# A change to a kernel

A Trainium2 kernel in raw Bass. Each change is traced through the code before it is run; then its result is given, and at the end why.

## The inputs

From the reference program:

~~~python
kernel_name = 'mk_prb_d1_jaxref_r4_2dd148'
~~~

The reference program's inputs, by name, type and shape:

~~~text
L0_attn_x: float32 [4, 1024, 256]
L0_attn_Wq: float32 [256, 256]
L0_attn_bq: float32 [256]
L0_attn_Wk: float32 [256, 256]
L0_attn_bk: float32 [256]
L0_attn_Wv: float32 [256, 256]
L0_attn_bv: float32 [256]
L0_attn_Wo: float32 [256, 256]
L0_attn_bo: float32 [256]
L0_ffn_router_w: float32 [16, 256]
L0_ffn_router_b: float32 [16]
L0_ffn_w1: float32 [1024, 256]
L0_ffn_b1: float32 [1024]
L0_ffn_w2: float32 [256, 1024]
L0_ffn_b2: float32 [256]
~~~

## The kernel

This version passes the check below. Parts that the changes do not touch are left out, as marked.

~~~python
from contextlib import ExitStack
import numpy as np
import concourse.bass as bass
from concourse import mybir
F32 = mybir.dt.float32
BF16 = mybir.dt.bfloat16
I32 = mybir.dt.int32
ALU = mybir.AluOpType
ACT = mybir.ActivationFunctionType
AX = mybir.AxisListType
P = 128
B, T, D = 4, 1024, 256
H, HD = 16, 16
F, NBLK, TOPK = 1024, 16, 4
NT = T // P
KB = D // P
FB = F // P
GH = 4
NG = H // GH
GROUPS = B * NG
HALF = 512
QTR = 256
VW = HD + 1
OW = 32
NTERM = 6
NPIECE = 3
KROWS = NTERM * HD
SROWS = KROWS + NPIECE
Q_PIECE = (0, 1, 2, 0, 1, 0)
K_PIECE = (0, 0, 0, 1, 1, 2)
BIG = 1e30
LOWEST = -3e38
EPS = 1e-5
SCALE = 1.0 / float(HD) ** 0.5
RSQRT_MAGIC = float(0x5F3759DF)
NEWTON = 4
LN_STEPS = 2 * NT + 3 + 3 * NEWTON
UNITS = [(c, j) for c in range(2) for j in range(NT) if j * P < (c + 1) * HALF]
NU = len(UNITS)
MAXU = [(3, 0, 512), (2, 0, 384), (1, 0, 256), (0, 0, 128), (4, 0, 512), (5, 0, 512), (6, 0, 512), (7, 0, 512),
        (7, 1, 512), (6, 1, 384), (5, 1, 256), (4, 1, 128)]
HALF_OF = [i // 4 for i, c, w in MAXU]
S_SLOTS, M_SLOTS, P_SLOTS, STACKS = 3, 3, 4, 3
RUN = 3
AHEAD = NU * GH + 8
STACK_INC = 16 * 2
PIECES_INC = 16 * 2 * NTERM
def chain(b, r):
    return b * 4 + r - 1
def diagonal(c, j):
    return j * P >= c * HALF
def hid(b, q, *blocks):
    return [("hid", b, q, m) for m in blocks]
def ffn(b, *tiles):
    return [("ffn", b, t, part) for t in tiles for part in range(2)]
def proj(b, *halves):
    return [("proj", b, r, c) for r, c in halves]
def xnT_of(b, *pairs):
    return [("xnT", b, u) for u in pairs]
def values_of(b, *tiles):
    return [("v", b, t) for t in tiles]
def out_of(b, *pairs):
    return [("out", b, u) for u in pairs]
def yT_of(b):
    return [("yT", b, u) for u in range(4)]
COST = {"hid": 2 * 4 * QTR + QTR, "ffn": FB // 2 * 4 * D, "proj": KB * 4 * HALF, "v": KB * 4 * (D + NBLK),
        "xnT": 4 * 2 * P, "unselT": NT * P, "yT": 4 * 2 * P, "out": 4 * 4 * D, "oT": 4 * 2 * P, "maxT": P}
ON_S = ("xnT", "proj", "v", "hid", "yT")
FIRST = (xnT_of(0, 0, 1, 2, 3) + proj(0, (0, 0), (0, 1), (1, 0), (1, 1)) + values_of(0, *range(NT))
         + proj(0, (2, 0), (2, 1), (3, 0), (3, 1)) + [("unselT", 0)] + hid(0, 0, *range(FB)))
def after(k, works):
    return [(k, what) for what in works]
def turned_maxima():
    return [(n * NU * GH + (NU * GH + 5 if half else 16 + (16 if n else 4)), n, half) for n in range(GROUPS)
            for half in range(2)]
def turned_o(n):
    at = {(8, 1): [("oT", n, 0)]}
    if n:
        at[2, 1] = [("oT", n - 1, 1)]
    return at
def group_work(b, g):
    more = b + 1 < B
    w = []
    if g == 0:
        if b:
            w += after(0, [("unselT", b)] + hid(b, 0, 0, 1, 2)) + after(4, yT_of(b - 1))
            w += after(5, out_of(b - 1, 0, 1) + hid(b, 0, 3) + out_of(b - 1, 2, 3) + hid(b, 0, 4, 5, 6, 7))
        else:
            w += after(0, ffn(b, 3) + hid(b, 2, *range(FB)) + ffn(b, 4))
        if more:
            w += after(8 if b else 9, xnT_of(b + 1, 0, 1, 2, 3) + proj(b + 1, (0, 0), (0, 1)))
    elif g == 1:
        if more:
            w += after(0, proj(b + 1, (1, 0)))
        if b:
            w += after(2, ffn(b, 0))
        if more:
            w += after(3, proj(b + 1, (1, 1)))
        if b:
            w += after(4, ffn(b, 1) + hid(b, 1, *range(FB)) + ffn(b, 2))
        else:
            w += after(4, ffn(b, 5) + hid(b, 3, 0, 1, 2, 3, 4, 5))
        if more:
            w += after(9, proj(b + 1, (2, 0)))
    elif g == 2:
        if more:
            w += after(0, proj(b + 1, (2, 1)))
        if b:
            w += after(1, ffn(b, 3) + hid(b, 2, 0, 1))
        else:
            w += after(1, hid(b, 3, 6, 7))
        if more:
            w += after(4, proj(b + 1, (3, 0))) + after(5, proj(b + 1, (3, 1)))
        if b:
            w += after(6, hid(b, 2, 2, 3, 4, 5, 6, 7) + ffn(b, 4, 5))
        else:
            w += after(7, ffn(b, 6))
    else:
        if more:
            w += after(0, values_of(b + 1, *range(NT)))
        if b:
            w += after(0, hid(b, 3, *range(FB)) + ffn(b, 6, 7))
        else:
            w += after(6, ffn(b, 7))
    return w
def width(k):
    c, j = UNITS[k]
    return (c + 1) * HALF - max(c * HALF, j * P)
READ_M = {"ffn": 800, "oT": 1250, "maxT": 500, "unselT": 1500, "out": 1450}
READ_S = {"hid": 900, "xnT": 1250, "proj": 1400, "v": 850, "yT": 1400}
def arrange():
    steps = []
    clock, m_read, s_read = 0, [0] * M_SLOTS, [0] * S_SLOTS
    maxima = [("max", n, j) for n in range(GROUPS) for j in range(NU * GH)]
    scored, maxed, summed = 0, 0, 0
    placed, to_turn, turned = {}, turned_maxima(), []
    def to_vector(columns, reads):
        nonlocal clock
        clock = max(clock, m_read[-M_SLOTS]) + columns
        m_read.append(max(m_read[-1], clock + 400) + reads)
    def to_scalar(columns, reads):
        nonlocal clock
        clock = max(clock, s_read[-S_SLOTS]) + columns
        s_read.append(max(s_read[-1], clock + 400) + reads)
    def do_max():
        nonlocal maxed
        what = maxima[maxed]
        w = MAXU[what[2] // GH][2]
        steps.append(what)
        maxed += 1
        to_vector(w, 5 * w // 2 + 290)
        placed[maxed] = m_read[-1] + 24000
    def do_score(n, k, h):
        nonlocal scored
        steps.append(("score", n, k, h))
        scored += 1
        w = width(k)
        to_scalar(w + (P if diagonal(*UNITS[k]) else 0), 11 * w // 5 + 60)
    def do_run():
        nonlocal summed, clock
        clock = max(clock, s_read[-1]) + 500
        for u in range(summed, summed + RUN):
            steps.append(("pv", u))
            clock += 4 * width(u % NU)
        summed += RUN
    def do_work(works):
        nonlocal clock
        what = works.pop(0)
        steps.append(what)
        if what[0] == "ffn":
            clock = max(clock, m_read[-M_SLOTS + 1]) + COST["ffn"]
            if maxed < len(maxima):
                do_max()
            steps.append(works.pop(0))
            to_vector(COST["ffn"], READ_M["ffn"])
            return 2 * COST["ffn"]
        if what[0] in ON_S:
            to_scalar(COST[what[0]], READ_S[what[0]])
        else:
            to_vector(COST[what[0]], READ_M[what[0]])
        return COST[what[0]]
    def turn_ready():
        count, n, half = to_turn[0] if to_turn else (0, GROUPS, 0)
        return n < GROUPS and (maxed >= count or maxed == len(maxima) and scored >= (GROUPS - 1) * NU * GH + 6)
    def do_turn():
        work = to_turn.pop(0)
        do_work([("maxT",) + work[1:]])
        turned.append(work[1:])
    def max_ready():
        return maxed < len(maxima) and maxed < scored + AHEAD and m_read[-M_SLOTS] <= clock
    def score_ready(n, k):
        if k in (0, 4) and ((n, k // 4) not in turned or placed[n * NU * GH + (48 if k else 16)] > clock):
            return False
        return s_read[-S_SLOTS] <= clock
    works = ffn(0, 0, 1) + hid(0, 1, *range(FB)) + ffn(0, 2)
    while maxed < 16 or not score_ready(0, 0):
        if turn_ready():
            do_turn()
        elif max_ready():
            do_max()
        elif works:
            do_work(works)
        else:
            clock += 50
    for n in range(GROUPS):
        later, pinned = group_work(n // NG, n % NG), turned_o(n)
        total, done = sum(COST[what[0]] for what in works + [what for _, what in later]), 0
        for i in range(NU * GH):
            k, h = i // GH, i % GH
            while later and later[0][0] <= k:
                works.append(later.pop(0)[1])
            while True:
                last_run = summed + RUN - 1
                share = total * (i + 1) / (NU * GH)
                run_ready = scored >= (last_run + 1) * GH
                due = n * NU + k >= last_run + 2 or n * NU + k >= summed + P_SLOTS
                if turn_ready():
                    do_turn()
                elif run_ready and (due or s_read[-1] <= clock):
                    do_run()
                elif max_ready():
                    do_max()
                elif works and done + COST[works[0][0]] / 2 <= share:
                    done += do_work(works)
                elif score_ready(n, k):
                    do_score(n, k, h)
                    break
                elif works and done < share + 8000:
                    done += do_work(works)
                else:
                    clock += 50
            for what in pinned.get((k, h), []):
                do_work([what])
        while works:
            do_work(works)
    do_run()
    return steps
STEPS = arrange()
NORMALISED = {0: 1, 3: 2, 7: 3}
TURNED = {}
_last = 0
for _what in STEPS:
    if _what[0] == "score":
        _last = (_what[1] * NU + _what[2]) * GH + _what[3]
    elif _what[0] == "proj" and _what[3] == 1:
        _at = _last + 3
        TURNED[_at // GH // NU, _at // GH % NU, _at % GH] = _what[1:3]
LAST = ([("oT", GROUPS - 1, 1)] + yT_of(B - 1) + out_of(B - 1, 0, 1, 2, 3))
ORDER = FIRST + STEPS + LAST
S_ORDER = [what for what in ORDER if what[0] in ON_S + ("score",)]
M_ORDER = [what[:3] for what in ORDER
           if what[0] not in ON_S + ("score", "pv") and (what[0] != "ffn" or what[3] == 1)]
S_COUNT = {what: n + 1 for n, what in enumerate(S_ORDER)}
M_COUNT = {what: n + 1 for n, what in enumerate(M_ORDER)}
class Ring:
    def __init__(self, order, slots):
        self.order, self.slots, self.n = order, slots, 0
    def take(self, *what):
        assert self.order[self.n] == what, (self.order[self.n], what)
        self.n += 1
        return (self.n - 1) % self.slots, self.n - 1
    def end(self):
        assert self.n == len(self.order)
def block_kernel(nc, x, wqT, bq, wkT, bk, wvT, bv, woT, bo, rwT, rb, w1T, b1, w2T, b2,
                 cos_c, sin_c, ident_c, identb_c, tri_c, sel_c, term_scratch, max_scratch, out):
    with ExitStack() as ctx:
        def sb(name, shape, dt=F32):
            return ctx.enter_context(nc.sbuf_tensor(name, shape, dt))
        def sem(name):
            return ctx.enter_context(nc.semaphore(name))
        s_bank = ctx.enter_context(nc.psum_tensor("s_bank", [P, S_SLOTS, HALF], F32))
        m_bank = ctx.enter_context(nc.psum_tensor("m_bank", [P, M_SLOTS, HALF], F32))
        o_bank = ctx.enter_context(nc.psum_tensor("o_bank", [P, 2, HALF], F32))
        x_sb = sb("x_sb", [P, NT, D])
        xnT = sb("xnT", [P, 2, KB, T])
        acc = sb("acc", [P, NT, D])
        wq_sb = sb("wq_sb", [P, KB, D])
        wk_sb = sb("wk_sb", [P, KB, D])
        wv_sb = sb("wv_sb", [P, KB, D + NBLK])
        wo_sb = sb("wo_sb", [P, KB, D])
        w1_sb = sb("w1_sb", [P, KB, F])
        w2_sb = sb("w2_sb", [P, FB, D])
        bqk_sb = sb("bqk_sb", [P, 2, KB])
        bv_sb = sb("bv_sb", [P, KB])
        rb_sb = sb("rb_sb", [P, NBLK])
        bo_sb = sb("bo_sb", [P, D])
        b1_sb = sb("b1_sb", [P, FB])
        cos_sb = sb("cos_sb", [P, T])
        sin_sb = sb("sin_sb", [P, T])
        ident = sb("ident", [P, P])
        identb = sb("identb", [P, P], BF16)
        tri = sb("tri", [P, HALF], BF16)
        tri_k = tri[:, HALF - P:HALF]
        sel = sb("sel", [P, FB, P], BF16)
        pieces = sb("pieces", [P, 2, NPIECE, T], BF16)
        q_st = sb("q_st", [P, STACKS, GH, T], BF16)
        k_st = sb("k_st", [P, STACKS, GH, T], BF16)
        v_sb = sb("v_sb", [P, 2, NT, H, VW])
        probs = sb("probs", [P, P_SLOTS, GH, HALF])
        hT = sb("hT", [P, FB, QTR])
        rope_sb = sb("rope_sb", [P, 2, 2, T])
        yT = rope_sb[:, 0]
        oT = sb("oT", [P, HALF])
        y_sb = sb("y_sb", [P, NT, D])
        b2_sb = y_sb[:, 0, :]
        unsel = sb("unsel", [P, NT, NBLK], BF16)
        unselT = sb("unselT", [P, T], BF16)
        logits = sb("logits", [P, NT, NBLK + TOPK])
        raw_logits = sb("raw_logits", [P, NT, NBLK])
        marked = sb("marked", [P, NT, NBLK + TOPK])
        top8 = sb("top8", [P, NT, 8])
        top4 = sb("top4", [P, NT, 8])
        part_max = sb("part_max", [P, GH, 4])
        row_max = sb("row_max", [P, 2, 2, GH, 4])
        max_neg = sb("max_neg", [P, GH * 4])
        max_rest = sb("max_rest", [P, GH * 4])
        max_pc = sb("max_pc", [P, 2, NPIECE, GH * 4], BF16)
        max_pcT = sb("max_pcT", [NPIECE * GH * 4, 2, P], BF16)
        recip = sb("recip", [P, 2, 4, GH])
        stats = sb("stats", [P, NT, 6])
        mv = sb("mv", [P, NT, 2])
        rstd = sb("rstd", [P, NT])
        var = sb("var", [P, NT])
        guess = sb("guess", [P, NT], I32)
        square = sb("square", [P, NT])
        x_in = sem("x_in")
        x_half_in = sem("x_half_in")
        acc_in = [sem("acc_in0"), sem("acc_in1")]
        ident_in = sem("ident_in")
        bqk_in = sem("bqk_in")
        bias_in = sem("bias_in")
        wqk_in, wv_in, w1_in, w2_in, wo_in = (sem(n) for n in ("wqk_in", "wv_in", "w1_in", "w2_in", "wo_in"))
        mask_in = sem("mask_in")
        rope_in = sem("rope_in")
        ones_set = sem("ones_set")
        pad_set = sem("pad_set")
        ln_step = sem("ln_step")
        xn_ready = sem("xn_ready")
        acc_ready = [sem("acc_ready0"), sem("acc_ready1")]
        s_fill = sem("s_fill")
        s_out = sem("s_out")
        m_fill = sem("m_fill")
        m_out = sem("m_out")
        dve_step = sem("dve_step")
        first_rope, first_high, first_rest, first_mid, first_low = (
            sem(n) for n in ("first_rope", "first_high", "first_rest", "first_mid", "first_low"))
        turned = sem("turned")
        rotated = sem("rotated")
        roped = sem("roped")
        high_done = sem("high_done")
        rest_done = sem("rest_done")
        mid_done = sem("mid_done")
        low_done = sem("low_done")
        pieces_out = [sem("pieces_out0"), sem("pieces_out1")]
        stacked = [sem(f"stacked{i}") for i in range(STACKS)]
        unsel_ready = sem("unsel_ready")
        max_step = sem("max_step")
        max_pcs = sem("max_pcs")
        max_out = [sem("max_out0"), sem("max_out1")]
        max_rows = [sem("max_rows0"), sem("max_rows1")]
        pv_done = sem("pv_done")
        o_out = sem("o_out")
        stored = [sem("stored0"), sem("stored1")]
        x_rows = x.rearrange("(b t p) d -> b p t d", p=P, t=NT)
        out_rows = out.rearrange("(b t p) d -> b p t d", p=P, t=NT)
        def rope_pair(r):
            return rope_sb[:, r % 2, 0, :], rope_sb[:, r % 2, 1, :]
        block = ctx.enter_context(nc.Block())
        @block.sync
        def _(sp):
            for h in range(2):
                t = slice(h * NT // 2, (h + 1) * NT // 2)
                sp.dma_start(x_sb[:, t, :], x_rows[0][:, t, :]).then_inc((x_half_in, x_in)[h], 16)
            sp.dma_start(ident[:], ident_c).then_inc(ident_in, 16)
            sp.dma_start(wq_sb[:], wqT.rearrange("(k p) n -> p k n", p=P)).then_inc(wqk_in, 16)
            sp.dma_start(wk_sb[:], wkT.rearrange("(k p) n -> p k n", p=P)).then_inc(wqk_in, 16)
            sp.dma_start(bqk_sb[:, 0, :], bq).then_inc(bqk_in, 16)
            sp.dma_start(bqk_sb[:, 1, :], bk).then_inc(bqk_in, 16)
            sp.dma_start(cos_sb[:], cos_c).then_inc(rope_in, 16)
            sp.dma_start(sin_sb[:], sin_c).then_inc(rope_in, 16)
            sp.dma_start(wv_sb[:, :, 0:D], wvT.rearrange("(k p) n -> p k n", p=P)).then_inc(wv_in, 16)
            sp.dma_start(wv_sb[:, :, D:D + NBLK], rwT.rearrange("(k p) n -> p k n", p=P)).then_inc(wv_in, 16)
            sp.dma_start(rb_sb[:], rb.partition_broadcast(P)).then_inc(bias_in, 16)
# ... lines 384 to 393 left out
            def load_acc(b, h):
                if b:
                    sp.wait_ge(stored[h], b * 16)
                t = slice(h * NT // 2, (h + 1) * NT // 2)
                sp.dma_start(acc[:, t, :], x_rows[b][:, t, :]).then_inc(acc_in[h], 16)
            def load_x(b):
                sp.wait_ge(s_out, S_COUNT["xnT", b - 1, NT // 2 - 1])
                sp.dma_start(x_sb[:], x_rows[b]).then_inc(x_in, 16)
            def store_out(b, h):
                sp.wait_ge(m_out, M_COUNT["out", b, 2 * h + 1])
                t = slice(h * NT // 2, (h + 1) * NT // 2)
                sp.dma_start(out_rows[b, :, t, :], acc[:, t, :]).then_inc(stored[h], 16)
            def store_pieces(b, r):
                for piece, done in enumerate((high_done, mid_done, low_done)):
                    if b == 0 and r < 2:
                        sp.wait_ge((first_high, first_mid, first_low)[piece], 2 * r + 2)
                    else:
                        sp.wait_ge(done, chain(b, r))
                    for t in range(NTERM):
                        if (Q_PIECE, K_PIECE)[r % 2][t] == piece:
                            sp.dma_start(term_scratch[b % 2, r, :, t], pieces[:, r % 2, piece, :]).then_inc(
                                pieces_out[r // 2], 16)
            def load_stacks(n):
                if n >= GROUPS:
                    return
                b, g = n // NG, n % NG
                mb, at = g // 2, n % STACKS
                sp.wait_ge(pieces_out[mb], (b + 1) * PIECES_INC)
                if n >= STACKS:
                    sp.wait_ge(s_out, S_COUNT["score", n - STACKS, NU - 1, GH - 1])
                for qk, stack in enumerate((q_st, k_st)):
                    heads = term_scratch[b % 2, 2 * mb + qk, (g % 2) * GH:(g % 2 + 1) * GH]
                    sp.dma_start(stack[0:KROWS, at], heads.rearrange("c t d n -> (t d) c n")).then_inc(stacked[at], 16)
            def place_maxima(n, half):
                if n >= GROUPS:
                    return
                sp.wait_ge(m_out, M_COUNT["maxT", n, half])
                if n:
                    sp.wait_ge(max_rows[half], n * 16)
                sp.dma_start(max_scratch[half], max_pcT[:, half, :]).then_inc(max_out[half], 16)
                sp.wait_ge(max_out[half], (n + 1) * 16)
                sp.dma_start(q_st[KROWS:SROWS, n % STACKS, :, half * HALF:(half + 1) * HALF],
                             max_scratch[half].rearrange("(k c i) m -> k c (i m)", k=NPIECE, c=GH)).then_inc(
                                 max_rows[half], 16)
            load_acc(0, 0)
            load_acc(0, 1)
            load_x(1)
            store_pieces(0, 0)
            store_pieces(0, 1)
            load_stacks(0)
            load_stacks(1)
            store_pieces(0, 2)
            place_maxima(0, 0)
            store_pieces(0, 3)
            for b in range(B):
                n = b * NG
                more = b + 1 < B
                place_maxima(n, 1)
                load_stacks(n + 2)
                place_maxima(n + 1, 0)
                if b:
                    store_out(b - 1, 0)
                    load_acc(b, 0)
                    store_out(b - 1, 1)
                    load_acc(b, 1)
                if b + 2 < B:
                    load_x(b + 2)
                place_maxima(n + 1, 1)
                load_stacks(n + 3)
                if more:
                    store_pieces(b + 1, 0)
                place_maxima(n + 2, 0)
                if more:
                    store_pieces(b + 1, 1)
                place_maxima(n + 2, 1)
                if more:
                    load_stacks(n + 4)
                place_maxima(n + 3, 0)
                if more:
                    store_pieces(b + 1, 2)
                place_maxima(n + 3, 1)
                if more:
                    load_stacks(n + 5)
                    store_pieces(b + 1, 3)
                    place_maxima(n + 4, 0)
            for h in range(2):
                store_out(B - 1, h)
            for h in range(2):
                sp.wait_ge(stored[h], B * 16)
        @block.gpsimd
        def _(pool):
            def turn(b, r):
                y, y2 = rope_pair(r)
                pool.wait_ge(turned, chain(b, r))
                nc.gpsimd.tensor_tensor(y2, y2, sin_sb[:], ALU.mult).then_inc(rotated, 1)
                nc.gpsimd.tensor_tensor(y, y, cos_sb[:], ALU.mult).then_inc(rotated, 1)
            def low_piece(b, r):
                pool.wait_ge(mid_done, chain(b, r))
                _, y2 = rope_pair(r)
                nc.gpsimd.tensor_tensor(pieces[:, r % 2, 2, :], y2, pieces[:, r % 2, 1, :],
                                        ALU.subtract).then_inc(low_done, 1)
            def rotate_and_split(b, r):
                y, y2 = rope_pair(r)
                high, mid, low = (pieces[:, r % 2, piece, :] for piece in range(NPIECE))
                turn(b, r)
                pool.wait_ge(rotated, chain(b, r) * 2)
                nc.gpsimd.tensor_tensor(y, y, y2, ALU.add).then_inc(roped, 1)
                pool.wait_ge(roped, chain(b, r))
                if r >= 2:
                    pool.wait_ge(pieces_out[0], (b + 1) * PIECES_INC)
                else:
                    pool.wait_ge(pieces_out[1], b * PIECES_INC)
                nc.gpsimd.tensor_copy(high, y).then_inc(high_done, 1)
                pool.wait_ge(high_done, chain(b, r))
                nc.gpsimd.tensor_tensor(y2, y, high, ALU.subtract).then_inc(rest_done, 1)
                pool.wait_ge(rest_done, chain(b, r))
                nc.gpsimd.tensor_copy(mid, y2).then_inc(mid_done, 1)
                low_piece(b, r)
            def normalise_x(b):
                pool.wait_ge(ln_step, (b + 1) * LN_STEPS)
                for t in range(NT):
                    nc.gpsimd.tensor_scalar(x_sb[:, t, :], x_sb[:, t, :], mv[:, t, 0:1], rstd[:, t:t + 1],
                                            ALU.subtract, ALU.mult).then_inc(xn_ready, 1)
            def split_maxima(n, half):
                if n >= GROUPS:
                    return
                pool.wait_ge(m_out, M_COUNT["max", n, (NU if half else 4) * GH - 1])
                if n:
                    pool.wait_ge(m_out, M_COUNT["maxT", n - 1, half])
                top = row_max[:, n % 2, half].rearrange("p h i -> p (h i)")
                done = 8 * n + 4 * half
                nc.gpsimd.tensor_scalar(max_neg[:], top, -1.0, None, ALU.mult).then_inc(max_step, 1)
                pool.wait_ge(max_step, done + 1)
                nc.gpsimd.tensor_copy(max_pc[:, half, 0, :], max_neg[:]).then_inc(max_step, 1)
                pool.wait_ge(max_step, done + 2)
                nc.gpsimd.tensor_tensor(max_rest[:], max_neg[:], max_pc[:, half, 0, :],
                                        ALU.subtract).then_inc(max_step, 1)
                pool.wait_ge(max_step, done + 3)
                nc.gpsimd.tensor_copy(max_pc[:, half, 1, :], max_rest[:]).then_inc(max_step, 1)
                pool.wait_ge(max_step, done + 4)
                nc.gpsimd.tensor_tensor(max_pc[:, half, 2, :], max_rest[:], max_pc[:, half, 1, :],
                                        ALU.subtract).then_inc(max_pcs, 1)
            def add_biases(b, h):
                t = slice(h * NT // 2, (h + 1) * NT // 2)
                pool.wait_ge(acc_in[h], b * 16 + 16)
                nc.gpsimd.tensor_tensor(acc[:, t, :], acc[:, t, :], bo_sb[:, None, :].broadcast_to([P, NT // 2, D]),
                                        ALU.add).then_inc(acc_ready[h], 1)
            nc.gpsimd.memset(unselT[:], 0.0).then_inc(ones_set, 1)
            nc.gpsimd.memset(v_sb[:, :, :, :, HD:VW], 1.0).then_inc(ones_set, 1)
            pool.wait_ge(xn_ready, NT)
            pool.wait_ge(ones_set, 2)
            nc.gpsimd.memset(k_st[KROWS:P, :, :, :], 1.0).then_inc(ones_set, 1)
            pool.wait_ge(ones_set, 3)
            pool.wait_ge(first_low, 4)
            pool.wait_ge(bias_in, 16 * 5)
            nc.gpsimd.tensor_tensor(bo_sb[:], bo_sb[:], b2_sb, ALU.add).then_inc(ones_set, 1)
            pool.wait_ge(ones_set, 4)
            add_biases(0, 0)
            add_biases(0, 1)
            pool.wait_ge(rope_in, 32)
            rotate_and_split(0, 2)
            split_maxima(0, 0)
            rotate_and_split(0, 3)
            for b in range(B):
                n = b * NG
                more = b + 1 < B
                split_maxima(n, 1)
                if b == 0:
                    normalise_x(1)
                split_maxima(n + 1, 0)
                split_maxima(n + 1, 1)
                if b:
                    add_biases(b, 0)
                    add_biases(b, 1)
                if more:
                    rotate_and_split(b + 1, 0)
                split_maxima(n + 2, 0)
                if more:
                    rotate_and_split(b + 1, 1)
                split_maxima(n + 2, 1)
                if more:
                    rotate_and_split(b + 1, 2)
                split_maxima(n + 3, 0)
                if more:
                    rotate_and_split(b + 1, 3)
                split_maxima(n + 3, 1)
                split_maxima(n + 4, 0)
                if b + 2 < B:
                    normalise_x(b + 2)
        @block.scalar
        def _(act):
            ring = Ring(S_ORDER, S_SLOTS)
            def filled(*what):
                slot, n = ring.take(*what)
                act.wait_ge(s_fill, n + 1)
                return s_bank[:, slot, :]
            def first_high_piece(r, c):
                half = slice(c * HALF, (c + 1) * HALF)
                y, _ = rope_pair(r)
                act.wait_ge(first_rope, 2 * r + c + 1)
                nc.scalar.activation(pieces[:, r, 0, half], y[:, half], ACT.Copy).then_inc(first_high, 1)
            def first_mid_piece(r, c):
                half = slice(c * HALF, (c + 1) * HALF)
                _, y2 = rope_pair(r)
                act.wait_ge(first_rest, 2 * r + c + 1)
                nc.scalar.activation(pieces[:, r, 1, half], y2[:, half], ACT.Copy).then_inc(first_mid, 1)
            def take_xnT(b, u):
                t = slice(2 * u * P, 2 * (u + 1) * P)
                bank = filled("xnT", b, u)
                nc.scalar.activation(xnT[:, b % 2, :, t], bank.rearrange("p (k n) -> p k n", k=KB),
                                     ACT.Copy).then_inc(s_out, 1)
            def take_projection(b, r, c):
                mb, qk = r // 2, r % 2
                y, _ = rope_pair(r)
                bank = filled("proj", b, r, c)
                if c == 0 and (b or r >= 2):
                    if b or r >= 4:
                        act.wait_ge(low_done, chain(b, r - 2))
                    else:
                        act.wait_ge(first_low, 2 * r - 2)
                nc.scalar.activation(y[:, c * HALF:(c + 1) * HALF], bank, ACT.Identity,
                                     bias=bqk_sb[:, qk, mb:mb + 1]).then_inc(s_out, 1)
            def take_v(b, t):
                bank = filled("v", b, t)
                nc.scalar.activation(v_sb[:, b % 2, t, :, 0:HD], bank[:, 0:D].rearrange("p (h d) -> p h d", h=H),
                                     ACT.Copy)
                nc.scalar.activation(raw_logits[:, t, :], bank[:, D:D + NBLK], ACT.Copy).then_inc(s_out, 1)
            def hidden(b, q, m):
                if m == 0 and (b or q):
                    act.wait_ge(m_fill, M_COUNT[("ffn", b, 2 * q - 1) if q else ("ffn", b - 1, NT - 1)])
                nc.scalar.activation(hT[:, m, :], filled("hid", b, q, m)[:, 0:QTR], ACT.Relu,
                                     bias=b1_sb[:, m:m + 1]).then_inc(s_out, 1)
            def take_yT(b, u):
                kb, h = u // 2, u % 2
                if b and u == 0:
                    act.wait_ge(m_fill, M_COUNT["out", b - 1, 3])
                if u == 0:
                    act.wait_ge(low_done, chain(min(b + 1, B - 1), 2))
                nc.scalar.activation(yT[:, kb, h * HALF:(h + 1) * HALF], filled("yT", b, u), ACT.Identity,
                                     bias=bv_sb[:, kb:kb + 1]).then_inc(s_out, 1)
            def take_o(n, c):
                act.wait_ge(pv_done, n * NU + (2 * RUN if c == 0 else NU))
                if n or c:
                    act.wait_ge(m_fill, M_COUNT[("oT", n, 0) if c else ("oT", n - 1, 1)])
                nc.scalar.activation(oT[:], o_bank[:, c, :], ACT.Copy).then_inc(o_out, 1)
            def exp(n, k, h):
                c, j = UNITS[k]
                w = (c + 1) * HALF - max(c * HALF, j * P)
                u = n * NU + k
                if h == 0 and u >= P_SLOTS:
                    act.wait_ge(pv_done, u - P_SLOTS + 1)
                nc.scalar.activation(probs[:, u % P_SLOTS, h, 0:w], filled("score", n, k, h)[:, 0:w], ACT.Exp,
                                     scale=SCALE).then_inc(s_out, 1)
            def take(what):
                if what[0] == "xnT":
                    take_xnT(*what[1:])
                elif what[0] == "proj":
                    take_projection(*what[1:])
                elif what[0] == "v":
                    take_v(*what[1:])
                elif what[0] == "hid":
                    hidden(*what[1:])
                elif what[0] == "yT":
                    take_yT(*what[1:])
            act.wait_ge(bqk_in, 32)
            for what in FIRST:
                if what == ("v", 0, 0):
                    act.wait_ge(ones_set, 2)
                if what == ("hid", 0, 0, 0):
                    act.wait_ge(bias_in, 16 * 5)
                take(what)
                if what == ("proj", 0, 0, 1):
                    first_high_piece(0, 0)
                if what == ("proj", 0, 1, 0):
                    first_high_piece(0, 1)
                if what == ("v", 0, 0):
                    first_mid_piece(0, 0)
                if what == ("v", 0, 2):
                    first_high_piece(1, 0)
                if what == ("v", 0, 3):
                    first_mid_piece(0, 1)
                if what == ("v", 0, 5):
                    first_high_piece(1, 1)
                if what == ("v", 0, 6):
                    first_mid_piece(1, 0)
                if what == ("v", 0, 7):
                    first_mid_piece(1, 1)
            for what in STEPS:
                if what[0] == "score":
                    n, k, h = what[1:]
                    exp(n, k, h)
                    if n and (k, h) == (1, 0):
                        take_o(n - 1, 1)
                    if (k, h) == (7, 0):
                        take_o(n, 0)
                else:
                    take(what)
            take_o(GROUPS - 1, 1)
            for what in LAST:
                take(what)
            ring.end()
        @block.tensor
        def _(pe):
            sring, mring = Ring(S_ORDER, S_SLOTS), Ring(M_ORDER, M_SLOTS)
            def s_free(*what):
                slot, n = sring.take(*what)
                if n >= S_SLOTS:
                    pe.wait_ge(s_out, n - S_SLOTS + 1)
                return s_bank[:, slot, :]
            def m_free(*what):
                slot, n = mring.take(*what)
                if n >= M_SLOTS:
                    pe.wait_ge(m_out, n - M_SLOTS + 1)
                return m_bank[:, slot, :]
            def turn_x(b, u):
                pe.wait_ge(xn_ready, b * NT + 2 * u + 2)
                bank = s_free("xnT", b, u)
                for k in range(KB):
                    for i in range(2):
                        at = (2 * k + i) * P
                        last = nc.tensor.transpose(bank[:, at:at + P], x_sb[:, 2 * u + i, k * P:(k + 1) * P], ident[:])
                last.then_inc(s_fill, 1)
            def project(b, r, c):
                mb, w = r // 2, (wq_sb, wk_sb)[r % 2]
                if r == 0:
                    pe.wait_ge(s_out, S_COUNT["xnT", b, NT // 2 - 1])
                bank = s_free("proj", b, r, c)
                for k in range(KB):
                    last = nc.tensor.matmul(bank, w[:, k, mb * P:(mb + 1) * P],
                                            xnT[:, b % 2, k, c * HALF:(c + 1) * HALF],
                                            start=(k == 0), stop=(k == KB - 1))
                last.then_inc(s_fill, 1)
            def values(b, t):
                bank = s_free("v", b, t)
                for k in range(KB):
                    last = nc.tensor.matmul(bank[:, 0:D + NBLK], xnT[:, b % 2, k, t * P:(t + 1) * P], wv_sb[:, k, :],
                                            start=(k == 0), stop=(k == KB - 1))
                last.then_inc(s_fill, 1)
            def turn_unselected(b):
                pe.wait_ge(unsel_ready, b + 1)
                bank = m_free("unselT", b)
                for t in range(NT):
                    last = nc.tensor.transpose(bank.bitcast(BF16)[0:NBLK, t * P:(t + 1) * P], unsel[:, t, :], identb[:])
                last.then_inc(m_fill, 1)
            def hidden(b, q, m):
                bank = s_free("hid", b, q, m)
                tokens = slice(q * QTR, (q + 1) * QTR)
                for k in range(KB):
                    nc.tensor.matmul(bank[:, 0:QTR], w1_sb[:, k, m * P:(m + 1) * P], xnT[:, b % 2, k, tokens],
                                     start=(k == 0), stop=False)
                if q == 0 and m == 0:
                    pe.wait_ge(m_out, M_COUNT["unselT", b])
                nc.tensor.matmul(bank[:, 0:QTR], sel[:, m, :], unselT[:, tokens], start=False,
                                 stop=True).then_inc(s_fill, 1)
            def ffn_tile(b, t, part):
                if part == 0:
                    n = M_COUNT["ffn", b, t] - 1
                    bank = m_bank[:, n % M_SLOTS, :]
                    if n >= M_SLOTS:
                        pe.wait_ge(m_out, n - M_SLOTS + 1)
                else:
                    bank = m_bank[:, mring.take("ffn", b, t)[0], :]
                for m in range(part * FB // 2, (part + 1) * FB // 2):
                    if t % 2 == 0:
# ... lines 758 to 762 left out
            def max_unit(n, k, h):
                at = n % STACKS
                if k == 0 and h == 0:
                    pe.wait_ge(stacked[at], (n // STACKS + 1) * STACK_INC)
                i, c, w = MAXU[k]
                bank = m_free("max", n, k * GH + h)
                nc.tensor.matmul(bank[:, 0:w], q_st[0:KROWS, at, h, i * P:(i + 1) * P],
                                 k_st[0:KROWS, at, h, c * HALF:c * HALF + w], start=True, stop=True).then_inc(m_fill, 1)
            def turn_maxima(n, half):
                pe.wait_ge(max_pcs, 2 * n + half + 1)
                bank = m_free("maxT", n, half)
                nc.tensor.transpose(bank.bitcast(BF16)[0:NPIECE * GH * 4, 0:P],
                                    max_pc[:, half].rearrange("p k r -> p (k r)"), identb[:]).then_inc(m_fill, 1)
            def turn_o(n, c):
                pe.wait_ge(o_out, 2 * n + c + 1)
                bank = m_free("oT", n, c)
                for t in range(4):
                    last = nc.tensor.transpose(bank[:, t * P:(t + 1) * P], oT[:, t * P:(t + 1) * P], ident[:])
                last.then_inc(m_fill, 1)
            def turn_y(b, u):
                kb, h = u // 2, u % 2
                if u == 0:
                    pe.wait_ge(m_out, M_COUNT["oT", b * NG + NG - 1, 1])
                bank = s_free("yT", b, u)
                for t in range(4):
                    last = nc.tensor.transpose(bank[:, t * P:(t + 1) * P], y_sb[:, 4 * h + t, kb * P:(kb + 1) * P],
                                               ident[:])
                last.then_inc(s_fill, 1)
            def out_tiles(b, u):
                if u == 0:
                    pe.wait_ge(s_out, S_COUNT["yT", b, 3])
                bank = m_free("out", b, u)
                for i in range(2):
                    t = 2 * u + i
                    for k in range(KB):
                        last = nc.tensor.matmul(bank[:, i * D:(i + 1) * D], yT[:, k, t * P:(t + 1) * P],
                                                wo_sb[:, k, :], start=(k == 0), stop=(k == KB - 1))
                last.then_inc(m_fill, 1)
            def score(n, k, h):
# ... lines 802 to 804 left out
                w = (c + 1) * HALF - q0
                if j == 0 and h == 0:
                    pe.wait_ge(max_rows[c], (n + 1) * 16)
                bank = s_free("score", n, k, h)
                last = nc.tensor.matmul(bank[:, 0:w], k_st[0:SROWS, at, h, j * P:(j + 1) * P],
                                        q_st[0:SROWS, at, h, q0:q0 + w], start=True, stop=not diagonal(c, j))
                if diagonal(c, j):
                    last = nc.tensor.matmul(bank[:, 0:P], tri_k, identb[:], start=False, stop=True)
                last.then_inc(s_fill, 1)
            def pv(u):
                n, k = u // NU, u % NU
                b, g = n // NG, n % NG
                c, j = UNITS[k]
                q0 = max(c * HALF, j * P) - c * HALF
                pe.wait_ge(s_out, S_COUNT["score", n, k, GH - 1])
                if j == 0 and n:
                    pe.wait_ge(o_out, 2 * n - 1 + c)
                for h in range(GH):
# ... lines 823 to 826 left out
            def work(what):
# ... lines 828 to 835 left out
                elif what[0] == "hid":
                    hidden(*what[1:])
                elif what[0] == "ffn":
                    ffn_tile(*what[1:])
                elif what[0] == "maxT":
# ... lines 841 to 860 left out
            for what in STEPS:
                if what == ("ffn", 0, 0, 0):
                    pe.wait_ge(w2_in, 16)
                if what == ("pv", 0):
# ... lines 865 to 869 left out
                elif what[0] == "pv":
                    pv(what[1])
                else:
                    work(what)
            for what in LAST:
# ... lines 875 to 878 left out
        def _(dve):
            ring = Ring(M_ORDER, M_SLOTS)
            ln_steps = [0]
            steps = [0]
            def filled(*what):
                slot, n = ring.take(*what)
                dve.wait_ge(m_fill, n + 1)
                return m_bank[:, slot, :]
            def link(ins):
                steps[0] += 1
                ins.then_inc(dve_step, 1)
                dve.wait_ge(dve_step, steps[0])
            def ln_link(ins):
                ln_steps[0] += 1
                ins.then_inc(ln_step, 1)
                dve.wait_ge(ln_step, ln_steps[0])
            def ln_stats(b, *tiles):
                for t in tiles:
                    if b == 0 and t == 0:
                        dve.wait_ge(x_half_in, 16)
                    elif t == (0 if b else NT // 2):
                        dve.wait_ge(x_in, b * 16 + 16)
                    ln_steps[0] += 1
                    nc.vector.bn_stats(stats[:, t, :], x_sb[:, t, :]).then_inc(ln_step, 1)
            def ln_variance():
                dve.wait_ge(ln_step, ln_steps[0])
                for t in range(NT):
                    ln_steps[0] += 1
                    nc.vector.bn_aggr(mv[:, t, :], stats[:, t, :]).then_inc(ln_step, 1)
                dve.wait_ge(ln_step, ln_steps[0])
                ln_link(nc.vector.tensor_scalar(var[:], mv[:, :, 1], EPS, None, ALU.add))
            def ln_guess():
                ln_link(nc.vector.tensor_scalar(guess[:], var[:].bitcast(I32), 1, None, ALU.logical_shift_right))
                ln_link(nc.vector.tensor_scalar(rstd[:].bitcast(I32), guess[:], -1.0, RSQRT_MAGIC, ALU.mult, ALU.add))
            def ln_newton():
                ln_link(nc.vector.tensor_tensor(square[:], rstd[:], rstd[:], ALU.mult))
                ln_link(nc.vector.scalar_tensor_tensor(square[:], square[:], -0.5, var[:], ALU.mult, ALU.mult))
                ln_link(nc.vector.scalar_tensor_tensor(rstd[:], square[:], 1.5, rstd[:], ALU.add, ALU.mult))
            def ln_factors():
                ln_variance()
                ln_guess()
                for _ in range(NEWTON):
                    ln_newton()
            def ln_part(b, k, h):
                if k < 2:
                    ln_stats(b, 4 * k + h)
                elif (k, h) == (2, 0):
                    ln_variance()
                elif (k, h) == (2, 2):
                    ln_guess()
                elif 3 <= k < 3 + NEWTON and h == 1:
                    ln_newton()
            def ln_apply(*tiles):
                for t in tiles:
                    nc.vector.tensor_scalar(x_sb[:, t, :], x_sb[:, t, :], mv[:, t, 0:1], rstd[:, t:t + 1],
                                            ALU.subtract, ALU.mult).then_inc(xn_ready, 1)
            def turn_halves(b, r):
                y, y2 = rope_pair(r)
                if b:
                    dve.wait_ge(low_done, chain(b, r - 2))
                dve.wait_ge(s_out, S_COUNT["proj", b, r, 1])
                nc.vector.stream_shuffle(y2, y, [p ^ (HD // 2) for p in range(32)]).then_inc(turned, 1)
            def first_rotation(r, c):
                half = slice(c * HALF, (c + 1) * HALF)
                y, y2 = (x[:, half] for x in rope_pair(r))
                dve.wait_ge(s_out, S_COUNT["proj", 0, r, c])
                link(nc.vector.stream_shuffle(y2, y, [p ^ (HD // 2) for p in range(32)]))
                nc.vector.tensor_tensor(y2, y2, sin_sb[:, half], ALU.mult)
                link(nc.vector.tensor_tensor(y, y, cos_sb[:, half], ALU.mult))
                nc.vector.tensor_tensor(y, y, y2, ALU.add).then_inc(first_rope, 1)
            def first_remainder(r, c):
                half = slice(c * HALF, (c + 1) * HALF)
                y, y2 = (x[:, half] for x in rope_pair(r))
                dve.wait_ge(first_high, 2 * r + c + 1)
                nc.vector.tensor_tensor(y2, y, pieces[:, r, 0, half], ALU.subtract).then_inc(first_rest, 1)
            def first_low_piece(r, c):
                half = slice(c * HALF, (c + 1) * HALF)
                _, y2 = rope_pair(r)
                dve.wait_ge(first_mid, 2 * r + c + 1)
                nc.vector.tensor_tensor(pieces[:, r, 2, half], y2[:, half], pieces[:, r, 1, half],
                                        ALU.subtract).then_inc(first_low, 1)
            def route_logits(b):
                dve.wait_ge(s_out, S_COUNT["v", b, NT - 1])
                link(nc.vector.tensor_tensor(logits[:, :, 0:NBLK], raw_logits[:],
                                             rb_sb[:, None, :].broadcast_to([P, NT, NBLK]), ALU.add))
                for t in range(NT):
                    last = nc.vector.max(top8[:, t, :], logits[:, t, 0:NBLK])
                link(last)
            def route_top():
                link(nc.vector.tensor_copy(top4[:, :, 0:TOPK], top8[:, :, 0:TOPK]))
                for t in range(NT):
                    last = nc.vector.match_replace(marked[:, t, :], top4[:, t, :], logits[:, t, :], -LOWEST)
                link(last)
                nc.vector.tensor_tensor(unsel[:], marked[:, :, 0:NBLK], logits[:, :, 0:NBLK],
                                        ALU.is_equal).then_inc(unsel_ready, 1)
            def take_unselected(b):
                bank = filled("unselT", b)
                if b == 0:
                    dve.wait_ge(ones_set, 1)
                nc.vector.tensor_copy(unselT[0:NBLK, :], bank.bitcast(BF16)[0:NBLK, :]).then_inc(m_out, 1)
            def max_unit(n, k, h):
# ... lines 980 to 984 left out
                to = row_max[:, n % 2, half, h, at:at + 1]
                if half and c == 0:
                    ins = nc.vector.tensor_reduce(part_max[:, h, at:at + 1], bank[:, 0:w], AX.X, ALU.max)
                else:
                    least = part_max[:, h, at:at + 1] if half else LOWEST
                    ins = nc.vector.tensor_tensor_reduce(bank[:, 0:w], bank[:, 0:w], tri[:, HALF - w:HALF],
                                                         1.0, least, ALU.add, ALU.max, to)
                ins.then_inc(m_out, 1)
            def copy_maxima(n, half):
                bank = filled("maxT", n, half)
                if n:
                    dve.wait_ge(max_out[half], n * 16)
                nc.vector.tensor_copy(max_pcT[:, half, :],
                                      bank.bitcast(BF16)[0:NPIECE * GH * 4, 0:P]).then_inc(m_out, 1)
            def add_ffn(b, t):
                bank = filled("ffn", b, t)
                dve.wait_ge(acc_ready[t // 4], b + 1)
                nc.vector.tensor_tensor(acc[:, t, :], acc[:, t, :], bank[:, 0:D], ALU.add).then_inc(m_out, 1)
            def normalise(n, c):
                b, g = n // NG, n % NG
                bank = filled("oT", n, c).rearrange("p (t h v) -> p t h v", t=4, h=GH)
                if b and g == 0 and c == 0:
                    dve.wait_ge(s_fill, S_COUNT["yT", b - 1, 3])
                elif n == 0 and c == 0:
                    dve.wait_ge(ones_set, 4)
                link(nc.vector.reciprocal(recip[:, c], bank[:, :, :, HD]))
                o = y_sb[:, 4 * c:4 * c + 4, g * GH * HD:(g + 1) * GH * HD].rearrange("p t (h d) -> p t h d", h=GH)
                nc.vector.tensor_tensor(o, bank[:, :, :, 0:HD],
                                        recip[:, c, :, :, None].broadcast_to([P, 4, GH, HD]),
                                        ALU.mult).then_inc(m_out, 1)
            def add_out(b, u):
                bank = filled("out", b, u)
                if u == 0:
                    dve.wait_ge(m_out, M_COUNT["ffn", b, NT - 1])
                nc.vector.tensor_tensor(acc[:, 2 * u:2 * u + 2, :], acc[:, 2 * u:2 * u + 2, :],
                                        bank.rearrange("p (i n) -> p i n", i=2), ALU.add).then_inc(m_out, 1)
            def take(what):
                if what[0] == "unselT":
                    take_unselected(*what[1:])
                elif what[0] == "ffn":
                    add_ffn(*what[1:])
                elif what[0] == "maxT":
                    copy_maxima(*what[1:])
                elif what[0] == "oT":
                    normalise(*what[1:])
                elif what[0] == "out":
                    add_out(*what[1:])
# ... lines 1032 to 1059 left out
            for what in STEPS:
                if what[0] == "max":
                    max_unit(what[1], what[2] // GH, what[2] % GH)
                elif what[0] == "score":
# ... lines 1064 to 1067 left out
                    if (n, k, h) in TURNED:
                        turn_halves(*TURNED[n, k, h])
                    if b + 1 < B and g == NG - 1 and (k, h) == (10, 0):
                        route_logits(b + 1)
                    if b + 1 < B and g == NG - 1 and (k, h) == (11, 0):
                        route_top()
                elif what[0] != "ffn" or what[3] == 1:
                    take(what[:3])
            for what in LAST:
# ... lines 1077 to 1096 left out
def kernel(**inputs):
# ... lines 1098 to 1110 left out
    args = [nc.dram_tensor(k, v.shape, mybir.dt.from_np(v.dtype), kind="ExternalInput").ap()
            for k, v in arrays.items()]
    pieces = nc.dram_tensor("term_scratch", [2, 4, P // HD, NTERM, HD, T], BF16, kind="Internal").ap()
    scratch = nc.dram_tensor("max_scratch", [2, NPIECE * GH * 4, P], BF16, kind="Internal").ap()
    out = nc.dram_tensor("out", [B * T, D], F32, kind="ExternalOutput").ap()
# ... lines 1116 to 1119 left out
~~~

## The check

Each version is built for the chip and then run in the instruction-level simulator with its race detector on. The run must end, and the outputs must be finite and agree with the reference within bounds. A version can fail by a data race, a semaphore race, a deadlock, NaN or inf, wrong values, a read of memory that it has not written, or a refusal by the build. The simulator fills memory that was never written with NaN and refuses most reads of bytes that still belong to an earlier tile.

## Change 1, to the kernel above

~~~diff
--- before.py
+++ after.py
@@ -71,7 +71,7 @@
 def after(k, works):
     return [(k, what) for what in works]
 def turned_maxima():
-    return [(n * NU * GH + (NU * GH + 5 if half else 16 + (16 if n else 4)), n, half) for n in range(GROUPS)
+    return [(n * NU * GH + (NU * GH + 12 if half else 16 + (24 if n else 4)), n, half) for n in range(GROUPS)
             for half in range(2)]
 def turned_o(n):
     at = {(8, 1): [("oT", n, 0)]}
@@ -186,6 +186,9 @@
         work = to_turn.pop(0)
         do_work([("maxT",) + work[1:]])
         turned.append(work[1:])
+    def work_ready():
+        kind = works[0][0]
+        return (s_read[-S_SLOTS] if kind in ON_S else m_read[-M_SLOTS + (kind == "ffn")]) <= clock
     def max_ready():
         return maxed < len(maxima) and maxed < scored + AHEAD and m_read[-M_SLOTS] <= clock
     def score_ready(n, k):
@@ -220,12 +223,12 @@
                     do_run()
                 elif max_ready():
                     do_max()
-                elif works and done + COST[works[0][0]] / 2 <= share:
+                elif works and done + COST[works[0][0]] / 2 <= share and work_ready():
                     done += do_work(works)
                 elif score_ready(n, k):
                     do_score(n, k, h)
                     break
-                elif works and done < share + 8000:
+                elif works and done < share + 8000 and work_ready():
                     done += do_work(works)
                 else:
                     clock += 50
@@ -558,9 +561,9 @@
                 n = b * NG
                 more = b + 1 < B
                 split_maxima(n, 1)
+                split_maxima(n + 1, 0)
                 if b == 0:
                     normalise_x(1)
-                split_maxima(n + 1, 0)
                 split_maxima(n + 1, 1)
                 if b:
                     add_biases(b, 0)
~~~

### Trace

1. The diff, hunk by hunk.
- `turned_maxima`: the max count at which `maxT` is placed moves. Half 1: 48n+53 to 48n+60. Half 0 for n≥1: 48n+32 to 48n+40. n=0 half 0 stays 20. This touches the order in `m_bank`, and M_COUNT and S_COUNT.
- `work_ready()` is new and reads only the lists `works`, `s_read`, `m_read` and `clock`.
- Two `elif works` arms gain `work_ready()`, so filler work moves among the scores.
- Pool: for b=0, `split_maxima(1, 0)` now precedes `normalise_x(1)`. It touches `max_neg`, `max_rest`, `max_pc`, `max_step`, `max_pcs`, `xn_ready`.

2. Constants: NU = 4+8 = 12, NU*GH = 48, AHEAD = 56, 16 groups, 768 maxima. Can `arrange` stop progressing? Score (n,0) needs half 0 turned: maxed ≥ 48n+40 with scored = 48n, and `maxed < scored + AHEAD` allows 48n+56. Score (n,4) needs 48n+60 with scored = 48n+16, limit 48n+72. For n=15 half 1, 780 exceeds 768; the second clause fires at maxed = 768 and scored ≥ 726, while score (15,4) comes at 736. Half 0 needs 760. The list 20, 60, 88, 108, 136 rises. Where work is not ready, `clock += 50` runs until it is. The index `-M_SLOTS + (kind == "ffn")` is -3 or -2 on a list that starts with three entries. Build-time progress holds.

3. Does the Pool swap close a cycle? `split_maxima(1,0)` waits for `M_COUNT["max", 1, 15]`, the 64th maximum. `turn_x(1,0)` on the PE waits for `xn_ready` of 10, now behind that. If `xnT(1,0)` preceded maximum 64 in ORDER, the PE would wait for ever. `xnT` of block 1 enters at k=9, scored ≥ 36. Score (0,4,0) already needs maxed ≥ 60, and its `placed[48]` lies 24000 cycles beyond the 48th read; at w = 512 a maximum costs 1570, so about 15 more follow, up to the limit of 72. Twenty scores then separate k=4 from k=9, and `max_ready` stands above the work arms. Maximum 64 comes first.

4. Semaphore counts after the swap: `done = 8*n + 4*half` gives 0, 4, 8, 12 in the order (0,0), (0,1), (1,0), (1,1), which is still the issue order. `normalise_x` increments neither `max_step` nor `max_pcs`. `max_pc[:, 0]` is rewritten only after the wait on `maxT(0,0)`. The last `max_rest` read of (0,1) is issued before the `max_neg` write of (1,0), and the `max_rest` rewrite in (1,0) stands behind the waits on `done + 1` and `done + 2`, the first of which is counted by that write. `max_neg` was read under `done + 3`. The added adjacency is ordered.

5. Does `maxT(1,1)` at 108 suffer? It needs `split_maxima(1,1)`, behind `normalise_x(1)`, which needs `ln_step`; `ln_part` ends at k=6, h=1. Maximum 108 needs scored about 52. The order holds.

6. SP queue against the later turns. `load_stacks(n+2)` follows `place_maxima(n,1)`, whose `maxT` is at 48n+60, while max(n+2,0) is number 48n+97. `load_stacks(n+3)` follows 48n+108, needed at 48n+145. n+4: 156 against 193. n+5: 204 against 241. All lie before the need.

7. Can delayed work starve DVE waits? `route_logits(b+1)` sits at score (10,0) of g=3 and waits for `S_COUNT["v", b+1, 7]`. For b=0 the total is 17408 + 8192 = 25600, 533 per score; the eighth `v` is due when 16320 ≤ share, i about 30, before i=40. Its gate `s_read[-S_SLOTS] <= clock` equals the score's own and stands above it, so scores do not overtake due S work. An M item at the head can wait, but `v` comes first in g=3.

8. `TURNED` uses `_last + 3`; a key collision needs `proj(·,1,1)` flushed at the end of g=1, yet hid and ffn work queues behind it from k=4. `ffn(b,0)` at g=1, k=2 needs `add_biases(b)`, behind maximum 48n+96; with scored 48n+56 the limit is 112 and 88 are already guaranteed. The PE columns per group exceed the vector time, so maxima sit near the limit. This margin is estimated, not exact.

9. Ring waits (`n - M_SLOTS + 1`) and counts are recomputed from ORDER on every engine, and works stay first in, first out, so `hT` reuse order survives. Some lines of the Vector engine's `max_unit`, which writes `row_max`, are left out.

10. Forecast: no fault established. The riskiest access is `xnT(1,0)` behind `split_maxima(1,0)`, closed by the raised count `NU * GH + 12` with `max_ready` ahead of the works. The residual risk is a deadlock from step 8.

Verdict before the run: it passes the check (chance of passing: 86 in 100).

### Result

The version deadlocked.

~~~text
DeadlockException: Deadlock detected!
simulate(): machine quiescent with 46 timeline(s) still parked — deadlock:
  core 0 I-10772: parked on SemWait { wait: SyncWait { sync_type: semaphore, id: 120, ant_name: Some("s_fill"), wait_mode: sem_ge_imm, wait_value: Some(319), wait_reg: None }, receive_overhead_ns: 7 }
  core 0 I-1808: parked on SemWait { wait: SyncWait { sync_type: semaphore, id: 120, ant_name: Some("s_fill"), wait_mode: sem_ge_imm, wait_value: Some(303), wait_reg: None }, receive_overhead_ns: 8 }
  core 0 I-226: parked on SemWait { wait: SyncWait { sync_type: semaphore, id: 123, ant_name: Some("m_out"), wait_mode: sem_ge_imm, wait_value: Some(309), wait_reg: None }, receive_overhead_ns: 0 }
  core 0 I-5366: parked on SemWait { wait: SyncWait { sync_type: semaphore, id: 123, ant_name: Some("m_out"), wait_mode: sem_ge_imm, wait_value: Some(300), wait_reg: None }, receive_overhead_ns: 29 }
[cut]
~~~

## Trying a fix

The cut message names no engines; these owners are recounted. Block 0's `FIRST`, prelude and groups 0 to 3 place 264 S items. Adding group 4's 48 scores, three `hid` and four `yT` gives 319, exactly `S_COUNT["yT", 0, 3]`, awaited by the Vector engine in `normalise(4, 0)`. So all scores precede `yT`, whereas `oT(4, 0)` is pinned at (8, 1). The PE fits, parked at `m_out` 300 behind that `oT`, with the Scalar engine at `s_fill` 303. The setting line is the first gated arm: `unselT(1)` heads `works` and needs a free M slot, but `max_ready` stands above and takes each one, blocking the S work behind it. Due Vector-read work must be placed without that gate. The second arm only runs ahead and may keep it; S work needs no cure.

~~~diff
--- before.py
+++ after.py
@@ -224,5 +224,6 @@
                 elif max_ready():
                     do_max()
-                elif works and done + COST[works[0][0]] / 2 <= share and work_ready():
+                elif (works and done + COST[works[0][0]] / 2 <= share
+                      and (works[0][0] not in ON_S or work_ready())):
                     done += do_work(works)
                 elif score_ready(n, k):
~~~

Group 4 holds 52224 columns of work, 1088 per score, and `yT(0, 3)` ends at 12032. It enters at score 16 with its share already passed, so it precedes `oT(4, 0)` at score 33. Due S work has the same slot test as a score and stands above it, so it cannot starve. The remaining risk is another order changed by the later `maxT` counts or the ahead gate, such as the `acc_ready` wait or a `TURNED` collision. Chance of passing: 81 in 100.

The patched version passed the check.

The run confirms that placing due M work without the slot gate removes the deadlock. No run tested the Pool swap, the later `maxT` counts or the remaining gates alone, and the patched version was not run on a chip. The patch cures the fault in the build-time order and adds no wait. It gives up part of the change: the gate for due `unselT`, `ffn` and `out` items. Putting the due arm above `max_ready()` may be another place to mend.

## Why change 1 failed

The rule comes from the code: an item whose result a pinned step awaits has to be placed in `ORDER` before that step, or so soon after it that nothing in between waits for that step, since each engine takes its own waits in program order. Before the change the due arm had no readiness test. A head such as `unselT` was placed once its share came, so the `yT` items behind it entered ahead of `("oT", 4, 0)`. The cycle is of semaphore waits on in-order queues, so a chip would hang too (not run).

The trace in hindsight. Step 7 asked the right question, whether delayed work starves a DVE wait, but tested only `route_logits`, in a group where `v` comes first. It set aside that "an M item at the head can wait", and its "scores do not overtake due S work" is false when such an item stands ahead of that work. Step 2's "Where work is not ready, `clock += 50` runs until it is" is false too: a ready score is placed meanwhile, and the flush at the end of the group places the rest without the test. No step visited `dve.wait_ge(s_fill, S_COUNT["yT", b - 1, 3])`, though `group_work` prints `[("unselT", b)]` ahead of `yT_of(b - 1)` and `turned_o` pins `oT` at (8, 1). Comparing the readiness tests of `max_ready` and `work_ready`, which ask for the same slot for `unselT`, would have shown the danger.

Step 8's "PE columns per group exceed the vector time" counts work that, once an M item at its head stalls, is placed only by the flush at the end of the group. Without it the model's PE side (maxima, scores, `pv`, `maxT`, `oT`) is about 63,700 and the vector side about 63,500, so maxima can keep the ring full. Step 8 also dismissed a late flush of `proj(·,1,1)` because work queues behind it; that does not follow, since for b ≥ 1 `ffn(b, 0)` queues ahead of it from k=2 and could be held by the M gate. The patched version drops that gate for due work.

Step 9's first-in-first-out remark is true, but it is what lets one stalled head hold `yT` back. Step 10's forecast fell with these; its named riskiest access was not the one that failed.

To carry over. When a static scheduler gains a readiness gate on a first-in-first-out work list, check which higher arm tests the same resource. Then check that every item a pinned step waits for is still placed before that step, or so soon after it that nothing in between waits for that step.
